# A change to a kernel

A Trainium2 kernel in raw Bass. Each change is traced through the code before it is run; then its result is given, and at the end why.

## The inputs

From the reference program:

~~~python
kernel_name = 'mk_flamingo_gated_d1_seqx_r8_43b7f8'
~~~

The reference program's inputs, by name, type and shape:

~~~text
x: float32 [32, 100, 128]
ctx_512: float32 [32, 1444, 64]
g_xattn: float32 [1]
g_ffn: float32 [1]
L0_xattn_Wq: float32 [128, 128]
L0_xattn_Wkv: float32 [256, 64]
L0_xattn_Wo: float32 [128, 128]
L0_ffn_wqkv: float32 [24, 128]
L0_ffn_w1: float32 [8, 704, 128]
L0_ffn_w2: float32 [8, 128, 352]
~~~

## The kernel

This version passes the check below. Parts that the changes do not touch are left out, as marked.

~~~python
from contextlib import ExitStack
import numpy as np
import concourse.bass as bass
from concourse import mybir
F32 = mybir.dt.float32
BF16 = mybir.dt.bfloat16
ALU = mybir.AluOpType
ACT = mybir.ActivationFunctionType
AX = mybir.AxisListType
B, NQ, D = 32, 100, 128
NK, L = 1444, 64
H, HD = 16, 8
NP = H // 2
E, F = 8, 352
EPS = 1e-5
SCALE = HD ** -0.5
LOWEST = -3.0e38
KT = -(-NK // 128)
ROWS = H * NQ
RT = -(-ROWS // 128)
CH = [482, 482, 480]
CO = [0, 482, 964]
NC = len(CH)
SM = RT * NC
UNITS = 2 * KT
HW = ROWS // 2
PW = 2 * NQ
KPART = [0, 0, 0, 1, 1, 2]
QPART = [0, 1, 2, 0, 1, 0]
UROWS = len(KPART) * HD
KROWS = 2 * UROWS + 2
CB = 4
CT = CB * NQ
NCH = B // CB
FT = [(0, 128), (128, 128), (256, 96)]
DMA = 16
COPIES = 2 * len(KPART)
PLAN = [[("s", 1, n) for n in (2 * u, 2 * u + 1) if n < SM] for u in range(UNITS)]
PLAN[5].append(("o", -1, 0))
PLAN[8].append(("y", -1, 0))
for _n, _u in enumerate((12, 14, 16)):
    PLAN[_u].append(("k", 2, _n))
PLAN[20].append(("m", 1, 0))
for _n, _u in enumerate((21, 22, 23)):
    PLAN[_u].append(("v", 1, _n))
FIRST = [("k", 0, n) for n in range(NC)] + [("s", 0, n) for n in range(SM)] \
    + [("k", 1, n) for n in range(NC)] + [("m", 0, 0)] + [("v", 0, n) for n in range(NC)]
ALL = "skvmoy"
def kinds_of(i):
    return "skvm" if i == 0 else "svmoy" if i == B - 2 else "oy" if i == B - 1 else ALL
def uses_of(kinds):
    return [use for units in PLAN for use in units if use[0] in kinds]
def key_rows(t):
    return min(128, NK - 128 * t)
def score_rows(t):
    return min(128, ROWS - 128 * t)
def build(nc, x, ctx_t, g_x, g_f, wq_t, wk_t, wv_t, wo_t, wr_t, w1_t, w2_t,
          ident, head_mask, pick_num, pick_den, rank, out):
    with ExitStack() as stack:
        def sb(name, shape, dt=F32):
            return stack.enter_context(nc.sbuf_tensor(name, shape, dt))
        def sem(name):
            return stack.enter_context(nc.semaphore(name))
        xs = sb("xs", [NQ, B * D])
        q_part = sb("q_part", [128, 3, B * NQ], BF16)
        ctx = sb("ctx", [L, 2, NK])
        k_full = sb("k_full", [128, NK])
        k_rest = sb("k_rest", [128, NK])
        k_hi = sb("k_hi", [128, 2, NK], BF16)
        k_mid = sb("k_mid", [128, NK], BF16)
        k_lo = sb("k_lo", [128, NK], BF16)
        k_stack = sb("k_stack", [128, 2, NP, NK], BF16)
        q_stack = sb("q_stack", [KROWS, 2, RT * 128], BF16)
        v_ones = sb("v_ones", [128, 2, KT, NP, 32])
        probs = sb("probs", [128, 4, HW])
        q_block = sb("q_block", [128, 2, H, NQ], BF16)
        maxes = sb("maxes", [128, RT, NC])
        neg_max = sb("neg_max", [128, RT])
        max_row = sb("max_row", [RT, 2, 128], BF16)
# ... lines 80 to 82 left out
        xn = sb("xn", [NQ, 2, CT * D // NQ])
        wq = sb("wq", [D, D])
        wk = sb("wk", [L, D])
# ... lines 86 to 88 left out
        idn = sb("idn", [128, 128])
# ... lines 90 to 95 left out
        stats = sb("stats", [NQ, B * 6])
        mean = sb("mean", [NQ, B])
        rstd = sb("rstd", [NQ, B])
        tmp = sb("tmp", [NQ, 4, B])
        mixed = sb("mixed", [NQ, B, 3 * E])
        route = sb("route", [NQ, 8, B, E])
        pick = sb("pick", [NQ, 6, B])
        gates = sb("gates", [NQ, B * E])
        xt = probs[:].rearrange("p a b -> p (a b)")
        q_full = k_full[:, 0:2 * CT].rearrange("p (a n) -> p a n", a=2)
        q_rest = k_rest[:, 0:2 * CT].rearrange("p (a n) -> p a n", a=2)
        k_flat = k_stack[:].rearrange("p a b n -> p (a b n)").bitcast(F32)
        w1 = k_flat[:, 0:E * 2 * F]
        w2 = k_flat[:, E * 2 * F:E * (2 * F + len(FT) * D)].rearrange("p (e t d) -> p e t d", e=E, t=len(FT))
        v_flat = v_ones[:].rearrange("p a b c d -> p (a b c d)")
        outer = [v_flat[0:NQ, n * B * E * E:(n + 1) * B * E * E].rearrange("q (b i j) -> q b i j", b=B, i=E)
                 for n in range(3)]
# ... lines 113 to 115 left out
        ps = stack.enter_context(nc.psum_tensor("ps", [128, 8, 512], F32))
        RING, OB = 4, 7
        x_in = sem("x_in")
        const_in = sem("const_in")
        w_in = sem("w_in")
        ctx_in = [sem("ctx_in0"), sem("ctx_in1")]
        k_in = sem("k_in")
        q_in = sem("q_in")
        max_in = sem("max_in")
        cleared = sem("cleared")
        v_step = sem("v_step")
        a_step = sem("a_step")
        v_asks = sem("v_asks")
        tanh_done = sem("tanh_done")
        xn_ready = sem("xn_ready")
        xn_turned = sem("xn_turned")
        xt_ready = sem("xt_ready")
        q_made = sem("q_made")
        q_scaled = sem("q_scaled")
        q_split = sem("q_split")
        k_made = sem("k_made")
# ... lines 137 to 140 left out
        block_ready = sem("block_ready")
        sm_made = sem("sm_made")
        sm_taken = sem("sm_taken")
        neg_ready = sem("neg_ready")
# ... lines 145 to 154 left out
        y_added = sem("y_added")
# ... lines 156 to 161 left out
        e_added = sem("e_added")
        out_done = sem("out_done")
        block = stack.enter_context(nc.Block())
        def at(i, it, off):
            return i + off
        def ring_read(eng, kind, b, n):
            if kind == "s":
                eng.wait_ge(sm_taken, b * SM + n + 1)
            elif kind == "k":
                eng.wait_ge(k_taken, b * NC + n + 1)
            elif kind == "v":
                eng.wait_ge(v_taken, b * NC + n + 1)
            elif kind == "m":
                eng.wait_ge(row_ready, b * 2 + 2)
            elif kind == "o":
                eng.wait_ge(on_ready, b + 1)
            else:
                eng.wait_ge(y_added, b + 1)
        def batches(eng, body, last=B):
            for i in (0, 1):
                body(i, 0, i, kinds_of(i), kinds_of(i - 1) if i else None)
            with eng.Fori(1, B // 2 - 1) as it:
                for par in (0, 1):
                    body(it * 2 + par, it, par, ALL, ALL)
            for i in (B - 2, B - 1):
                body(i, i // 2, i % 2, kinds_of(i), kinds_of(i - 1))
        @block.sync
        def _(sp):
            step = CB * 2
            for n in range(0, B, step):
                sp.dma_start(xs[:, n * D:(n + step) * D].rearrange("q (b d) -> q b d", b=step),
                             x[n:n + step].rearrange("b q d -> q b d")).then_inc(x_in, DMA)
            for dst, src in ((idn, ident), (wq, wq_t), (wk, wk_t)):
                sp.dma_start(dst[:], src).then_inc(const_in, DMA)
            for b in (0, 1):
                sp.dma_start(ctx[:, b, :], ctx_t[b]).then_inc(ctx_in[b], DMA)
            for dst, src in ((hmask, head_mask), (wv, wv_t), (wo, wo_t), (wr, wr_t), (rnk, rank),
                             (pnum, pick_num), (pden, pick_den)):
                sp.dma_start(dst[:], src).then_inc(const_in, DMA)
            for n, g in enumerate((g_x, g_f)):
                sp.dma_start(g_in[:, n:n + 1], g.rearrange("(a b) -> a b", a=1).to_broadcast([NQ, 1])) \
                    .then_inc(const_in, DMA)
            def held(value):
                return value if isinstance(value, int) else sp.snap(sp.to_reg(value))
            def stacks(b, par, parts, tokens):
                sp.wait_ge(k_taken, parts)
                sp.wait_ge(k_parted, parts)
                for s, part in enumerate(KPART):
                    src = (k_hi[:, par, :], k_mid[:], k_lo[:])[part]
                    for u in (0, 1):
                        r = u * UROWS + s * HD
                        sp.dma_start(k_stack[r:r + HD, par, :, :], src[64 * u:64 * u + 64, :]).then_inc(k_in, DMA)
                for s, part in enumerate(QPART):
                    for u in (0, 1):
                        r = u * UROWS + s * HD
                        dst = q_stack[r:r + HD, par, 0:ROWS].rearrange("p (h n) -> p h n", h=NP)
                        sp.dma_start(dst[:, :, u * NQ:(u + 1) * NQ],
                                     q_part[64 * u:64 * u + 64, part, bass.ds(tokens, NQ)]).then_inc(q_in, DMA)
            def max_rows(par, parts):
                sp.wait_ge(row_ready, parts)
                for n in (0, 1):
                    dst = q_stack[2 * UROWS + n:2 * UROWS + n + 1, par, :].rearrange("p (t n) -> p t n", t=RT)
                    sp.dma_start(dst, max_row[:, n, :]).then_inc(max_in, DMA)
            sp.wait_ge(cleared, 6)
            sp.wait_ge(q_split, 3 * NCH)
            stacks(0, 0, NC, 0)
            max_rows(0, 2)
            def body(i, it, par, kinds, before):
                if "s" not in kinds:
                    return
                units, copies, copied = held(i * UNITS), held((i + 1) * (COPIES * DMA)), held((i + 1) * (2 * DMA))
                parts, tokens, turned = held((i + 2) * NC), held((i + 1) * NQ), held((i + 2) * 2)
                if "k" in kinds:
                    done, first = held((i + 1) * NC), held((i + 2) * (L * NK))
                    src = ctx_t.rearrange("b l k -> (b l k)")[bass.ds(first, L * NK)].rearrange("(l k) -> l k", l=L)
                    sp.wait_ge(v_made, done)
                if "o" in kinds:
                    sp.wait_ge(st_made, units)
                sp.wait_ge(k_in, copies)
                sp.wait_ge(q_in, copies)
                stacks(i + 1, 1 - par, parts, tokens)
                if "k" in kinds:
                    sp.dma_start(ctx[:, par, :], src).then_inc(ctx_in[par], DMA)
                sp.wait_ge(max_in, copied)
                max_rows(1 - par, turned)
            batches(sp, body)
            sp.wait_ge(st_made, B * UNITS)
            sp.dma_start(w1, w1_t).then_inc(w_in, DMA)
            for t, (f0, fr) in enumerate(FT):
                sp.dma_start(w2[0:fr, :, t, :], w2_t[:, f0:f0 + fr, :].rearrange("e f d -> f e d")).then_inc(w_in, DMA)
            with sp.Fori(0, NCH) as c:
                sp.wait_ge(e_added, c * E + E)
                sp.dma_start(out[bass.ds(c * CB, CB)].rearrange("b q d -> q b d"),
                             xs[:, bass.ds(c * (CB * D), CB * D)].rearrange("q (b d) -> q b d", b=CB)) \
                    .then_inc(out_done, DMA)
            sp.wait_ge(out_done, NCH * DMA)
        @block.gpsimd
        def _(pool):
            pool.memset(q_stack[:], 0.0).then_inc(cleared, 1)
            pool.memset(maxes[:], 0.0).then_inc(cleared, 1)
            pool.memset(v_ones[:, :, :, :, 2 * HD:32], 1.0).then_inc(cleared, 1)
            pool.wait_ge(cleared, 3)
            pool.memset(v_ones[:, :, KT - 1, :, :], 0.0).then_inc(cleared, 1)
            pool.wait_ge(cleared, 4)
            pool.memset(v_ones[0:key_rows(KT - 1), :, KT - 1, :, 2 * HD:32], 1.0).then_inc(cleared, 1)
            pool.memset(k_stack[2 * UROWS:KROWS, :, :, :], 1.0).then_inc(cleared, 1)
            def block_q(b, par):
                q = q_part[:, 0, bass.ds(b * NQ, NQ)]
                pool.tensor_tensor(q_block[:, par, :, :], q.unsqueeze(1).to_broadcast([128, H, NQ]),
                                   hmask[:].unsqueeze(2).to_broadcast([128, H, NQ]), ALU.mult).then_inc(block_ready, 1)
            def part_k(b, par):
                pool.wait_ge(k_taken, (b + 1) * NC)
                if not (isinstance(b, int) and b == 0):
                    pool.wait_ge(k_in, b * COPIES * DMA)
                pool.tensor_tensor(k_mid[:], k_full[:], k_hi[:, par, :], ALU.subtract).then_inc(k_parted, 1)
                pool.tensor_tensor(k_rest[:], k_full[:], k_hi[:, par, :], ALU.subtract).then_inc(k_parted, 1)
                pool.wait_ge(k_parted, b * 3 + 2)
                pool.tensor_tensor(k_lo[:], k_rest[:], k_mid[:], ALU.subtract).then_inc(k_parted, 1)
            pool.wait_ge(const_in, DMA * 12)
            pool.wait_ge(q_split, 3 * NCH)
            block_q(0, 0)
            block_q(1, 1)
            part_k(0, 0)
            part_k(1, 1)
            def body(i, it, par, kinds, before):
                if "k" in kinds:
                    pool.wait_ge(sm_made, (i + 1) * SM)
                    block_q(i + 2, par)
                    part_k(i + 2, par)
            batches(pool, body)
        @block.scalar
        def _(act):
            act.wait_ge(const_in, DMA * 12)
            act.wait_ge(cleared, 6)
            act.activation(g_tanh[:], g_in[:], ACT.Tanh).then_inc(tanh_done, 1)
            def root(phase):
                act.wait_ge(v_asks, 1 if phase == 0 else 2)
                act.activation(tmp[:, 3, :], tmp[:, 2, :], ACT.Sqrt).then_inc(a_step, 1)
            def take_xt(phase, c):
                act.wait_ge(xn_turned, phase * NCH + c + 1)
                act.activation(xt[:, c * CT:(c + 1) * CT], ps[:, c % 2, 0:CT], ACT.Copy).then_inc(xt_ready, 1)
            root(0)
            for c in range(NCH):
                take_xt(0, c)
                if c >= 2:
                    act.wait_ge(q_split, 3 * (c - 1))
                act.wait_ge(q_made, c + 1)
                act.activation(q_full[:, c % 2, :], ps[:, 2 + c % 2, 0:CT], ACT.Copy, scale=SCALE).then_inc(q_scaled, 1)
            def take_k(b, it, par, n, bank):
                act.wait_ge(k_made, b * NC + n + 1)
                if n == 0 and not isinstance(b, int) or n == 0 and b >= 1:
                    act.wait_ge(k_parted, b * 3)
                if n == 0 and (not isinstance(b, int) or b >= 2):
                    act.wait_ge(sm_made, (b - 1) * SM)
                    act.wait_ge(k_in, (b - 1) * COPIES * DMA)
                if n == 0 and isinstance(b, int) and b == 0:
                    act.wait_ge(q_split, 3 * NCH)
                src = ps[:, bank, 0:CH[n]]
                act.activation(k_full[:, CO[n]:CO[n] + CH[n]], src, ACT.Copy)
                act.activation(k_hi[:, par, CO[n]:CO[n] + CH[n]], src, ACT.Copy).then_inc(k_taken, 1)
            def take_v(b, par, n, bank):
                act.wait_ge(v_made, b * NC + n + 1)
                if n == 0 and (not isinstance(b, int) or b >= 2):
                    act.wait_ge(pv_done, (b - 1) * UNITS)
                full = sum(key_rows(t) == 128 for t in range(4 * n, 4 * n + 4))
                src = ps[:, bank, :].rearrange("p (t h c) -> p t h c", t=4, h=NP)
                dst = v_ones[:, par, 4 * n:4 * n + 4, :, 0:2 * HD]
                last = act.activation(dst[:, 0:full], src[:, 0:full], ACT.Copy)
                if full < 4:
                    r = key_rows(KT - 1)
                    last = act.activation(dst[0:r, full], src[0:r, full], ACT.Copy)
                last.then_inc(v_taken, 1)
            n_use = 0
            for kind, b, n in FIRST:
                if kind == "k":
                    take_k(b, 0, b % 2, n, RING + n_use % 3)
                elif kind == "v":
                    take_v(b, b % 2, n, RING + n_use % 3)
                n_use += 1
            used = [n_use]
            def copy_o(b, last=False):
                act.wait_ge(pv_done, (b + 1) * UNITS)
                if not isinstance(b, int) or b >= 1:
                    act.wait_ge(nd_made, b)
                act.activation(o_sum[:], ps[:, OB, 0:4 * NQ], ACT.Copy).then_inc(o_copied, 1)
            def body(i, it, par, kinds, before):
                for u in range(UNITS):
                    act.wait_ge(st_made, i * UNITS + u + 1)
                    if not isinstance(i, int) or i * UNITS + u >= 4:
                        act.wait_ge(pv_done, i * UNITS + u - 3)
                    r = key_rows(u // 2)
                    act.activation(probs[0:r, u % 4, :].rearrange("p (a n) -> p a n", a=2),
                                   ps[0:r, 2 * (u % 2):2 * (u % 2) + 2, 0:CT], ACT.Exp).then_inc(exp_done, 1)
                    if u == 1 and "o" in kinds:
                        copy_o(i - 1)
                    for kind, off, n in PLAN[u]:
                        if kind in kinds:
                            bank = RING + used[0] % 3
                            used[0] += 1
                            if kind == "k":
                                take_k(i + off, it, par, n, bank)
                            elif kind == "v":
                                take_v(i + off, 1 - par, n, bank)
# ... lines 365 to 369 left out
            for g in range(2):
                act.wait_ge(mixed_made, g + 1)
                act.activation(mixed[:, g * B // 2:(g + 1) * B // 2, :],
                               ps[0:NQ, 2 + g, 0:B // 2 * 3 * E].rearrange("q (b e) -> q b e", b=B // 2),
                               ACT.Copy).then_inc(mixed_taken, 1)
            act.wait_ge(v_asks, 3)
            act.activation(outer[1], outer[0], ACT.Exp).then_inc(a_step, 1)
            act.wait_ge(v_asks, 4)
            act.activation(pick[:, 3, :], pick[:, 2, :], ACT.Exp).then_inc(a_step, 1)
            def silus(c, e, first):
                for t, (f0, fr) in enumerate(FT):
                    n = (c * E + e) * len(FT) + t
                    act.wait_ge(h_made, n + 1)
                    if not (first and e == 0):
                        act.wait_ge(h_ready, n - 2)
                    act.activation(silu[0:fr, t, :], ps[0:fr, 2 * t, 0:CT], ACT.Silu).then_inc(silu_done, 1)
            for e in range(E):
                silus(0, e, True)
# ... lines 388 to 391 left out
        def _(dve):
            steps = [0]
            def step(ins):
                ins.then_inc(v_step, 1)
                steps[0] += 1
                dve.wait_ge(v_step, steps[0])
            def norm(phase):
                with dve.Fori(0, B) as b:
                    dve.bn_stats(stats[:, bass.ds(b * 6, 6)], xs[:, bass.ds(b * D, D)]).then_inc(v_step, 1)
                steps[0] += B
                dve.wait_ge(v_step, steps[0])
                st = stats[:].rearrange("q (b s) -> q s b", s=6)
                step(dve.tensor_tensor(tmp[:, 0, :], st[:, 1, :], st[:, 4, :], ALU.add))
                step(dve.tensor_scalar(mean[:], tmp[:, 0, :], 0.5, None, ALU.mult))
                step(dve.tensor_tensor(tmp[:, 1, :], st[:, 1, :], st[:, 4, :], ALU.subtract))
                step(dve.tensor_tensor(tmp[:, 0, :], tmp[:, 1, :], tmp[:, 1, :], ALU.mult))
                step(dve.scalar_tensor_tensor(tmp[:, 1, :], tmp[:, 0, :], D / 4, st[:, 2, :], ALU.mult, ALU.add))
                step(dve.tensor_tensor(tmp[:, 0, :], tmp[:, 1, :], st[:, 5, :], ALU.add))
                dve.tensor_scalar(tmp[:, 2, :], tmp[:, 0, :], 1.0 / D, EPS, ALU.mult, ALU.add).then_inc(v_asks, 1)
                dve.wait_ge(a_step, 1 if phase == 0 else 2)
                step(dve.reciprocal(tmp[:, 0, :], tmp[:, 3, :]))
                step(dve.tensor_tensor(tmp[:, 1, :], tmp[:, 0, :], tmp[:, 0, :], ALU.mult))
                step(dve.tensor_tensor(tmp[:, 3, :], tmp[:, 1, :], tmp[:, 2, :], ALU.mult))
                step(dve.tensor_scalar(tmp[:, 1, :], tmp[:, 3, :], -0.5, 1.5, ALU.mult, ALU.add))
                step(dve.tensor_tensor(rstd[:], tmp[:, 0, :], tmp[:, 1, :], ALU.mult))
            def norm_chunk(phase, c):
                n = phase * NCH + c
                if n >= 2:
                    dve.wait_ge(xn_turned, n - 1)
                dst = xn[:, c % 2, :].rearrange("q (b d) -> q b d", b=CB)
                src = xs[:, c * CB * D:(c + 1) * CB * D].rearrange("q (b d) -> q b d", b=CB)
                of = slice(c * CB, (c + 1) * CB)
                step(dve.tensor_tensor(dst, src, mean[:, of].unsqueeze(2).to_broadcast([NQ, CB, D]), ALU.subtract))
                dve.tensor_tensor(dst, dst, rstd[:, of].unsqueeze(2).to_broadcast([NQ, CB, D]), ALU.mult) \
                    .then_inc(xn_ready, 1)
            def split_q(c):
                of = slice(c * CT, (c + 1) * CT)
                dve.wait_ge(q_scaled, c + 1)
                full, rest = q_full[:, c % 2, :], q_rest[:, c % 2, :]
                dve.tensor_copy(q_part[:, 0, of], full).then_inc(q_split, 1)
                dve.wait_ge(q_split, 3 * c + 1)
                step(dve.tensor_tensor(rest, full, q_part[:, 0, of], ALU.subtract))
                dve.tensor_copy(q_part[:, 1, of], rest).then_inc(q_split, 1)
                dve.wait_ge(q_split, 3 * c + 2)
                dve.tensor_tensor(q_part[:, 2, of], rest, q_part[:, 1, of], ALU.subtract).then_inc(q_split, 1)
            dve.wait_ge(x_in, (B // CB // 2) * DMA)
            norm(0)
            for c in range(NCH):
                norm_chunk(0, c)
                if c >= 1:
                    split_q(c - 1)
            split_q(NCH - 1)
            def take_max(b, n, bank):
                t, c = n // NC, n % NC
                r = score_rows(t)
                dve.wait_ge(sm_made, b * SM + n + 1)
                dve.tensor_reduce(maxes[0:r, t, c:c + 1], ps[0:r, bank, 0:CH[c]], AX.X, ALU.max).then_inc(sm_taken, 1)
                if n == SM - 1:
                    dve.wait_ge(sm_taken, b * SM + SM)
                    dve.tensor_reduce(neg_max[:], maxes[:], AX.X, ALU.max, negate=True).then_inc(neg_ready, 1)
            def part_max(b, bank):
                dve.wait_ge(max_turned, b + 1)
                if not isinstance(b, int) or b >= 1:
                    dve.wait_ge(max_in, b * 2 * DMA)
                dve.tensor_copy(max_row[:, 0, :], ps[0:RT, bank, 0:128]).then_inc(row_ready, 1)
                dve.wait_ge(row_ready, b * 2 + 1)
                dve.tensor_tensor(max_row[:, 1, :], ps[0:RT, bank, 0:128], max_row[:, 0, :], ALU.subtract) \
                    .then_inc(row_ready, 1)
            def divide(b, bank):
                dve.wait_ge(nd_made, b + 1)
                dve.reciprocal(den_inv[:], ps[:, bank, 0:NQ]).then_inc(inv_ready, 1)
                dve.wait_ge(inv_ready, b + 1)
                if not isinstance(b, int) or b >= 1:
                    dve.wait_ge(y_made, b)
                dve.tensor_tensor(o_norm[:], ps[:, bank, 128:128 + NQ], den_inv[:], ALU.mult).then_inc(on_ready, 1)
            def add_y(b, bank):
                dve.wait_ge(y_made, b + 1)
                row = xs[:, bass.ds(b * D, D)]
                dve.scalar_tensor_tensor(row, ps[0:NQ, bank, 0:D], g_tanh[:, 0:1], row, ALU.mult, ALU.add) \
                    .then_inc(y_added, 1)
            dve.wait_ge(cleared, 6)
            dve.wait_ge(tanh_done, 1)
            used = [0]
            def take(kind, b, n):
                bank = RING + used[0] % 3
                used[0] += 1
                if kind == "s":
                    take_max(b, n, bank)
                elif kind == "m":
                    part_max(b, bank)
                elif kind == "o":
                    divide(b, bank)
                elif kind == "y":
                    add_y(b, bank)
            for kind, b, n in FIRST:
                take(kind, b, n)
            def body(i, it, par, kinds, before):
                for kind, off, n in uses_of(kinds):
                    take(kind, i + off, n)
            batches(dve, body)
            take("o", B - 1, 0)
            take("y", B - 1, 0)
            dve.wait_ge(y_added, B)
            norm(1)
            for c in range(NCH):
                norm_chunk(1, c)
            dve.wait_ge(mixed_taken, 2)
            q, k, v = (mixed[:, :, n * E:(n + 1) * E] for n in range(3))
            wide = [NQ, B, E, E]
# ... lines 501 to 512 left out
            def over_e(t):
                return t.unsqueeze(2).to_broadcast([NQ, B, E])
            def best(values, chosen, top):
                step(dve.tensor_reduce(top, values, AX.X, ALU.max))
                step(dve.tensor_tensor(route[:, 4, :, :], values, over_e(top), ALU.is_equal))
                step(dve.tensor_tensor(route[:, 5, :, :], route[:, 4, :, :],
                                       rnk[:].unsqueeze(1).to_broadcast([NQ, B, E]), ALU.mult))
                step(dve.tensor_reduce(pick[:, 4, :], route[:, 5, :, :], AX.X, ALU.max))
                step(dve.tensor_tensor(chosen, route[:, 5, :, :], over_e(pick[:, 4, :]), ALU.is_equal))
            best(logits, route[:, 1, :, :], pick[:, 0, :])
            step(dve.scalar_tensor_tensor(route[:, 3, :, :], route[:, 1, :, :], LOWEST, logits, ALU.mult, ALU.add))
            best(route[:, 3, :, :], route[:, 2, :, :], pick[:, 1, :])
            dve.tensor_tensor(pick[:, 2, :], pick[:, 1, :], pick[:, 0, :], ALU.subtract).then_inc(v_asks, 1)
            dve.wait_ge(a_step, 4)
            step(dve.tensor_scalar(pick[:, 4, :], pick[:, 3, :], 1.0, None, ALU.add))
# ... lines 528 to 534 left out
            def gate_h(c, e, first):
                for t, (f0, fr) in enumerate(FT):
                    s = c * E + e
                    dve.wait_ge(silu_done, s * len(FT) + t + 1)
                    if t == 0 and not (first and e < 2):
                        dve.wait_ge(e_made, s - 1)
                    dve.tensor_tensor(hid[0:fr, e % 2, t, :], silu[0:fr, t, :], ps[0:fr, 2 * t + 1, 0:CT], ALU.mult) \
                        .then_inc(h_ready, 1)
            def add_expert(c, e, first):
                s = c * E + e
                dve.wait_ge(e_made, s + 1)
                if not (first and e == 0):
                    dve.wait_ge(e_added, s)
                for t in range(CB):
                    row = xs[:, bass.ds(c * (CB * D) + t * D, D)]
                    ins = dve.scalar_tensor_tensor(row, ps[0:NQ, 6 + e % 2, t * D:(t + 1) * D],
                                                   gates[:, bass.ds(c * (CB * E) + (t * E + e), 1)], row,
                                                   ALU.mult, ALU.add)
                ins.then_inc(e_added, 1)
            def experts(c, first):
                for e in range(E):
                    gate_h(c, e, first)
                    if e:
                        add_expert(c, e - 1, first)
                    elif not first:
                        add_expert(c - 1, E - 1, first)
# ... lines 561 to 565 left out
        def _(pe):
            def turn_chunk(phase, c):
                pe.wait_ge(xn_ready, phase * NCH + c + 1)
                if phase or c >= 2:
                    pe.wait_ge(xt_ready, phase * NCH + c - 1)
                for t in range(CB):
                    mm = pe.transpose(ps[:, c % 2, t * NQ:(t + 1) * NQ], xn[:, c % 2, t * D:(t + 1) * D],
                                      idn[0:NQ, 0:NQ])
                mm.then_inc(xn_turned, 1)
            def make_q(c):
                pe.wait_ge(xt_ready, c + 1)
                if c >= 2:
                    pe.wait_ge(q_scaled, c - 1)
                pe.matmul(ps[:, 2 + c % 2, 0:CT], wq[:], xt[:, c * CT:(c + 1) * CT], start=True, stop=True) \
                    .then_inc(q_made, 1)
            pe.wait_ge(const_in, DMA * 12)
            for c in range(NCH):
                turn_chunk(0, c)
                if c >= 1:
                    make_q(c - 1)
            make_q(NCH - 1)
            def make_k(b, it, par, n, bank):
                if n == 0:
                    pe.wait_ge(ctx_in[par], (it + 1) * DMA)
                pe.matmul(ps[:, bank, 0:CH[n]], wk[:], ctx[:, par, CO[n]:CO[n] + CH[n]], start=True, stop=True) \
                    .then_inc(k_made, 1)
            def make_v(par, n, bank):
                for t in range(4 * n, 4 * n + 4):
                    r = key_rows(t)
                    mm = pe.matmul(ps[0:r, bank, (t % 4) * D:(t % 4 + 1) * D], ctx[:, par, t * 128:t * 128 + r],
                                   wv[:], start=True, stop=True)
                mm.then_inc(v_made, 1)
            def make_scores(b, par, n, bank):
                t, c = n // NC, n % NC
                r = score_rows(t)
                if t == 0:
                    pe.wait_ge(k_taken, b * NC + c + 1)
                if n == 0:
                    pe.wait_ge(block_ready, b + 1)
                rows = q_block[:, par, :, :].rearrange("p h n -> p (h n)")[:, t * 128:t * 128 + r]
                pe.matmul(ps[0:r, bank, 0:CH[c]], rows, k_hi[:, par, CO[c]:CO[c] + CH[c]],
                          start=True, stop=True).then_inc(sm_made, 1)
            def turn_max(b, bank):
                pe.wait_ge(neg_ready, b + 1)
                pe.transpose(ps[0:RT, bank, 0:128], neg_max[:], idn[:]).then_inc(max_turned, 1)
            def gather(b, bank):
                pe.wait_ge(o_copied, b + 1)
                for pick_, at_ in ((pden, 0), (pnum, 128)):
                    for n in range(4):
                        mm = pe.matmul(ps[:, bank, at_:at_ + NQ], pick_[:, n, :], o_sum[:, n * NQ:(n + 1) * NQ],
                                       start=(n == 0), stop=(n == 3))
                mm.then_inc(nd_made, 1)
            def make_y(b, bank):
                pe.wait_ge(on_ready, b + 1)
                pe.matmul(ps[0:NQ, bank, 0:D], o_norm[:], wo[:], start=True, stop=True).then_inc(y_made, 1)
            def make(kind, b, it, par, n, bank):
                if kind == "s":
                    make_scores(b, par, n, bank)
                elif kind == "k":
                    make_k(b, it, par, n, bank)
                elif kind == "v":
                    make_v(par, n, bank)
                elif kind == "m":
                    turn_max(b, bank)
                elif kind == "o":
                    gather(b, bank)
                else:
                    make_y(b, bank)
            used = [0]
            for n_use, (kind, b, n) in enumerate(FIRST):
                if n_use >= 3:
                    ring_read(pe, *FIRST[n_use - 3])
                make(kind, b, 0, b % 2, n, RING + n_use % 3)
            used[0] = len(FIRST)
            def scores(i, par, u):
                t, half = u // 2, u % 2
                r = key_rows(t)
                if u == 0:
                    pe.wait_ge(k_in, (i + 1) * COPIES * DMA)
                    pe.wait_ge(q_in, (i + 1) * COPIES * DMA)
                    pe.wait_ge(max_in, (i + 1) * 2 * DMA)
                if not isinstance(i, int) or i * UNITS + u >= 2:
                    pe.wait_ge(exp_done, i * UNITS + u - 1)
                for n in range(4):
                    hp = 4 * half + n
# ... lines 651 to 654 left out
            def product(i, par, u):
                t, half = u // 2, u % 2
                pe.wait_ge(exp_done, i * UNITS + u + 1)
                if u == 0:
                    pe.wait_ge(v_taken, (i + 1) * NC)
                    if not isinstance(i, int) or i >= 1:
                        pe.wait_ge(o_copied, i)
                for n in range(4):
                    mm = pe.matmul(ps[32 * n:32 * n + 32, OB, half * PW:(half + 1) * PW],
                                   v_ones[:, par, t, 4 * half + n, :], probs[:, u % 4, n * PW:(n + 1) * PW],
                                   start=(u == 0), stop=(t == KT - 1), skip_group_check=True)
                mm.then_inc(pv_done, 1)
            def body(i, it, par, kinds, before):
                uses = uses_of(kinds)
                past = [(k, o - 1, n) for k, o, n in uses_of(before)[-3:]] if before else \
                    [(k, o, n) for k, o, n in FIRST[-3:]]
                line = past + uses
                if len(line) < len(past) + 1:
                    line = past
                at_use = [3]
                for u in range(UNITS):
                    scores(i, par, u)
                    if u >= 2:
                        product(i, par, u - 2)
                    elif not isinstance(i, int) or i >= 1:
                        product(i - 1, 1 - par, UNITS - 2 + u)
                    for kind, off, n in PLAN[u]:
                        if kind in kinds:
                            k_, o_, n_ = line[at_use[0] - 3]
                            ring_read(pe, k_, i + o_, n_)
                            make(kind, i + off, it + 1, par if kind == "k" else 1 - par, n, RING + used[0] % 3)
                            at_use[0] += 1
                            used[0] += 1
            batches(pe, body)
            for u in (UNITS - 2, UNITS - 1):
                product(B - 1, 1, u)
            ring_read(pe, "v", B - 1, NC - 1)
# ... lines 692 to 694 left out
            def mix(c):
                pe.wait_ge(xt_ready, NCH + c + 1)
                for b in range(c * CB, (c + 1) * CB):
                    n = b % (B // 2)
                    mm = pe.matmul(ps[0:NQ, 2 + b // (B // 2), n * 3 * E:(n + 1) * 3 * E],
                                   xt[:, b * NQ:(b + 1) * NQ], wr[:], start=True, stop=True)
                if c % (NCH // 2) == NCH // 2 - 1:
                    mm.then_inc(mixed_made, 1)
# ... lines 703 to 706 left out
            mix(NCH - 1)
            pe.wait_ge(w_in, (1 + len(FT)) * DMA)
            pe.wait_ge(mixed_taken, 2)
            pe.wait_ge(y_added, B)
            def first_product(c, e, first):
                for t, (f0, fr) in enumerate(FT):
                    n = (c * E + e) * len(FT) + t
                    if not (first and e == 0):
                        pe.wait_ge(h_ready, n - 2)
                    for half in (0, 1):
                        at_ = e * 2 * F + half * F + f0
                        mm = pe.matmul(ps[0:fr, 2 * t + half, 0:CT], w1[:, at_:at_ + fr],
                                       xt[:, bass.ds(c * CT, CT)], start=True, stop=True)
                    mm.then_inc(h_made, 1)
            def second_product(c, e, first):
                s = c * E + e
                pe.wait_ge(h_ready, (s + 1) * len(FT))
                if not (first and e < 2):
                    pe.wait_ge(e_added, s - 1)
                for m in range(CB):
                    for t, (f0, fr) in enumerate(FT):
                        mm = pe.matmul(ps[0:NQ, 6 + e % 2, m * D:(m + 1) * D],
                                       hid[0:fr, e % 2, t, m * NQ:(m + 1) * NQ], w2[0:fr, e, t, :],
                                       start=(t == 0), stop=(t == len(FT) - 1))
                mm.then_inc(e_made, 1)
            def experts(c, first):
                for e in range(E):
                    first_product(c, e, first)
                    if e:
                        second_product(c, e - 1, first)
                    elif not first:
                        second_product(c - 1, E - 1, first)
# ... lines 739 to 742 left out
_OUT = (B, NQ, D)
def kernel(x, ctx_512, g_xattn, g_ffn, L0_xattn_Wq, L0_xattn_Wkv, L0_xattn_Wo, L0_ffn_wqkv, L0_ffn_w1, L0_ffn_w2):
    import concourse.bacc as _bacc
    from concourse.bass_utils import run_bass_kernel_spmd as _run
    def turned(a, *axes):
        return np.ascontiguousarray(np.transpose(a, axes or None))
# ... lines 749 to 760 left out
    arrays = {
# ... lines 762 to 775 left out
        "rank": np.tile(np.arange(E, 0, -1, dtype=np.float32), (NQ, 1)),
    }
    nc = _bacc.Bacc("TRN2", target_bir_lowering=False, num_devices=1)
    args = [nc.dram_tensor(f"in_{k}", a.shape, mybir.dt.from_np(a.dtype), kind="ExternalInput").ap()
            for k, a in arrays.items()]
    args.append(nc.dram_tensor("out", _OUT, F32, kind="ExternalOutput").ap())
# ... lines 782 to 785 left out
~~~

## The check

Each version is built for the chip and then run in the instruction-level simulator with its race detector on. The run must end, and the outputs must be finite and agree with the reference within bounds. A version can fail by a data race, a semaphore race, a deadlock, NaN or inf, wrong values, a read of memory that it has not written, or a refusal by the build. The simulator fills memory that was never written with NaN and refuses most reads of bytes that still belong to an earlier tile.

## Change 1, to the kernel above

~~~diff
--- before.py
+++ after.py
@@ -35,19 +35,23 @@
 FT = [(0, 128), (128, 128), (256, 96)]
 DMA = 16
 COPIES = 2 * len(KPART)
-PLAN = [[("s", 1, n) for n in (2 * u, 2 * u + 1) if n < SM] for u in range(UNITS)]
-PLAN[5].append(("o", -1, 0))
-PLAN[8].append(("y", -1, 0))
-for _n, _u in enumerate((12, 14, 16)):
-    PLAN[_u].append(("k", 2, _n))
-PLAN[20].append(("m", 1, 0))
-for _n, _u in enumerate((21, 22, 23)):
-    PLAN[_u].append(("v", 1, _n))
-FIRST = [("k", 0, n) for n in range(NC)] + [("s", 0, n) for n in range(SM)] \
-    + [("k", 1, n) for n in range(NC)] + [("m", 0, 0)] + [("v", 0, n) for n in range(NC)]
-ALL = "skvmoy"
+AHEAD = 13
+PLAN = [[] for _ in range(UNITS)]
+for _u, _use in ((2, ("k", 2, 0)), (4, ("k", 2, 1)), (6, ("k", 2, 2)), (7, ("o", -1, 0)), (10, ("y", -1, 0)),
+                 (17, ("m", 1, 0)), (19, ("v", 1, 0)), (20, ("v", 1, 1)), (22, ("v", 1, 2))):
+    PLAN[_u].append(_use)
+_n = AHEAD
+for _u in range(UNITS):
+    while len(PLAN[_u]) < 2:
+        PLAN[_u].insert(0, ("s", 1, _n) if _n < SM else ("t", 2, _n - SM))
+        _n += 1
+assert _n == SM + AHEAD
+FIRST = [("k", 0, n) for n in range(NC)] + [("s", 0, n) for n in range(SM)] + [("k", 1, n) for n in range(NC)] \
+    + [("m", 0, 0)] + [("s", 1, n) for n in range(4)] + [("v", 0, n) for n in range(NC)] \
+    + [("s", 1, n) for n in range(4, AHEAD)]
+ALL = "skvmoyt"
 def kinds_of(i):
-    return "skvm" if i == 0 else "svmoy" if i == B - 2 else "oy" if i == B - 1 else ALL
+    return "skvmt" if i == 0 else "svmoy" if i == B - 2 else "oy" if i == B - 1 else ALL
 def uses_of(kinds):
     return [use for units in PLAN for use in units if use[0] in kinds]
 def key_rows(t):
@@ -70,6 +74,8 @@
         k_mid = sb("k_mid", [128, NK], BF16)
         k_lo = sb("k_lo", [128, NK], BF16)
         k_stack = sb("k_stack", [128, 2, NP, NK], BF16)
+        q_full = sb("q_full", [128, 2, CT])
+        q_rest = sb("q_rest", [128, 2, CT])
         q_stack = sb("q_stack", [KROWS, 2, RT * 128], BF16)
         v_ones = sb("v_ones", [128, 2, KT, NP, 32])
         probs = sb("probs", [128, 4, HW])
@@ -102,8 +108,6 @@
         pick = sb("pick", [NQ, 6, B])
         gates = sb("gates", [NQ, B * E])
         xt = probs[:].rearrange("p a b -> p (a b)")
-        q_full = k_full[:, 0:2 * CT].rearrange("p (a n) -> p a n", a=2)
-        q_rest = k_rest[:, 0:2 * CT].rearrange("p (a n) -> p a n", a=2)
         k_flat = k_stack[:].rearrange("p a b n -> p (a b n)").bitcast(F32)
         w1 = k_flat[:, 0:E * 2 * F]
         w2 = k_flat[:, E * 2 * F:E * (2 * F + len(FT) * D)].rearrange("p (e t d) -> p e t d", e=E, t=len(FT))
@@ -127,6 +131,7 @@
         a_step = sem("a_step")
         v_asks = sem("v_asks")
         tanh_done = sem("tanh_done")
+        stats_ready = sem("stats_ready")
         xn_ready = sem("xn_ready")
         xn_turned = sem("xn_turned")
         xt_ready = sem("xt_ready")
@@ -165,7 +170,7 @@
         def at(i, it, off):
             return i + off
         def ring_read(eng, kind, b, n):
-            if kind == "s":
+            if kind in "st":
                 eng.wait_ge(sm_taken, b * SM + n + 1)
             elif kind == "k":
                 eng.wait_ge(k_taken, b * NC + n + 1)
@@ -188,13 +193,13 @@
         @block.sync
         def _(sp):
             step = CB * 2
+            for dst, src in ((idn, ident), (wq, wq_t), (wk, wk_t)):
+                sp.dma_start(dst[:], src).then_inc(const_in, DMA)
+            sp.dma_start(ctx[:, 0, :], ctx_t[0]).then_inc(ctx_in[0], DMA)
             for n in range(0, B, step):
                 sp.dma_start(xs[:, n * D:(n + step) * D].rearrange("q (b d) -> q b d", b=step),
                              x[n:n + step].rearrange("b q d -> q b d")).then_inc(x_in, DMA)
-            for dst, src in ((idn, ident), (wq, wq_t), (wk, wk_t)):
-                sp.dma_start(dst[:], src).then_inc(const_in, DMA)
-            for b in (0, 1):
-                sp.dma_start(ctx[:, b, :], ctx_t[b]).then_inc(ctx_in[b], DMA)
+            sp.dma_start(ctx[:, 1, :], ctx_t[1]).then_inc(ctx_in[1], DMA)
             for dst, src in ((hmask, head_mask), (wv, wv_t), (wo, wo_t), (wr, wr_t), (rnk, rank),
                              (pnum, pick_num), (pden, pick_den)):
                 sp.dma_start(dst[:], src).then_inc(const_in, DMA)
@@ -211,6 +216,8 @@
                     for u in (0, 1):
                         r = u * UROWS + s * HD
                         sp.dma_start(k_stack[r:r + HD, par, :, :], src[64 * u:64 * u + 64, :]).then_inc(k_in, DMA)
+                if isinstance(b, int) and b == 0:
+                    sp.wait_ge(q_split, 1)
                 for s, part in enumerate(QPART):
                     for u in (0, 1):
                         r = u * UROWS + s * HD
@@ -223,9 +230,9 @@
                     dst = q_stack[2 * UROWS + n:2 * UROWS + n + 1, par, :].rearrange("p (t n) -> p t n", t=RT)
                     sp.dma_start(dst, max_row[:, n, :]).then_inc(max_in, DMA)
             sp.wait_ge(cleared, 6)
-            sp.wait_ge(q_split, 3 * NCH)
             stacks(0, 0, NC, 0)
             max_rows(0, 2)
+            sp.wait_ge(q_split, NCH)
             def body(i, it, par, kinds, before):
                 if "s" not in kinds:
                     return
@@ -278,11 +285,12 @@
                 pool.wait_ge(k_parted, b * 3 + 2)
                 pool.tensor_tensor(k_lo[:], k_rest[:], k_mid[:], ALU.subtract).then_inc(k_parted, 1)
             pool.wait_ge(const_in, DMA * 12)
-            pool.wait_ge(q_split, 3 * NCH)
+            part_k(0, 0)
+            pool.wait_ge(q_scaled, 1)
             block_q(0, 0)
             block_q(1, 1)
-            part_k(0, 0)
             part_k(1, 1)
+            pool.wait_ge(q_scaled, NCH)
             def body(i, it, par, kinds, before):
                 if "k" in kinds:
                     pool.wait_ge(sm_made, (i + 1) * SM)
@@ -300,13 +308,19 @@
             def take_xt(phase, c):
                 act.wait_ge(xn_turned, phase * NCH + c + 1)
                 act.activation(xt[:, c * CT:(c + 1) * CT], ps[:, c % 2, 0:CT], ACT.Copy).then_inc(xt_ready, 1)
-            root(0)
-            for c in range(NCH):
-                take_xt(0, c)
+            def take_first(uses):
+                for n_use, (kind, b, n) in enumerate(uses):
+                    if kind == "k":
+                        take_k(b, 0, b % 2, n, RING + n_use % 3)
+                    elif kind == "v":
+                        take_v(b, b % 2, n, RING + n_use % 3)
+            def take_q(c):
                 if c >= 2:
-                    act.wait_ge(q_split, 3 * (c - 1))
+                    act.wait_ge(q_split, c - 1)
                 act.wait_ge(q_made, c + 1)
-                act.activation(q_full[:, c % 2, :], ps[:, 2 + c % 2, 0:CT], ACT.Copy, scale=SCALE).then_inc(q_scaled, 1)
+                src = ps[:, 2 + c % 2, 0:CT]
+                act.activation(q_full[:, c % 2, :], src, ACT.Copy, scale=SCALE)
+                act.activation(q_part[:, 0, c * CT:(c + 1) * CT], src, ACT.Copy, scale=SCALE).then_inc(q_scaled, 1)
             def take_k(b, it, par, n, bank):
                 act.wait_ge(k_made, b * NC + n + 1)
                 if n == 0 and not isinstance(b, int) or n == 0 and b >= 1:
@@ -314,8 +328,6 @@
                 if n == 0 and (not isinstance(b, int) or b >= 2):
                     act.wait_ge(sm_made, (b - 1) * SM)
                     act.wait_ge(k_in, (b - 1) * COPIES * DMA)
-                if n == 0 and isinstance(b, int) and b == 0:
-                    act.wait_ge(q_split, 3 * NCH)
                 src = ps[:, bank, 0:CH[n]]
                 act.activation(k_full[:, CO[n]:CO[n] + CH[n]], src, ACT.Copy)
                 act.activation(k_hi[:, par, CO[n]:CO[n] + CH[n]], src, ACT.Copy).then_inc(k_taken, 1)
@@ -331,14 +343,15 @@
                     r = key_rows(KT - 1)
                     last = act.activation(dst[0:r, full], src[0:r, full], ACT.Copy)
                 last.then_inc(v_taken, 1)
-            n_use = 0
-            for kind, b, n in FIRST:
-                if kind == "k":
-                    take_k(b, 0, b % 2, n, RING + n_use % 3)
-                elif kind == "v":
-                    take_v(b, b % 2, n, RING + n_use % 3)
-                n_use += 1
-            used = [n_use]
+            take_first(FIRST[:NC])
+            root(0)
+            for c in range(NCH):
+                take_xt(0, c)
+                if c >= 1:
+                    take_q(c - 1)
+            take_q(NCH - 1)
+            take_first([("", 0, 0)] * NC + FIRST[NC:])
+            used = [len(FIRST)]
             def copy_o(b, last=False):
                 act.wait_ge(pv_done, (b + 1) * UNITS)
                 if not isinstance(b, int) or b >= 1:
@@ -396,10 +409,7 @@
                 steps[0] += 1
                 dve.wait_ge(v_step, steps[0])
             def norm(phase):
-                with dve.Fori(0, B) as b:
-                    dve.bn_stats(stats[:, bass.ds(b * 6, 6)], xs[:, bass.ds(b * D, D)]).then_inc(v_step, 1)
-                steps[0] += B
-                dve.wait_ge(v_step, steps[0])
+                dve.wait_ge(stats_ready, (phase + 1) * B)
                 st = stats[:].rearrange("q (b s) -> q s b", s=6)
                 step(dve.tensor_tensor(tmp[:, 0, :], st[:, 1, :], st[:, 4, :], ALU.add))
                 step(dve.tensor_scalar(mean[:], tmp[:, 0, :], 0.5, None, ALU.mult))
@@ -418,23 +428,23 @@
                 n = phase * NCH + c
                 if n >= 2:
                     dve.wait_ge(xn_turned, n - 1)
-                dst = xn[:, c % 2, :].rearrange("q (b d) -> q b d", b=CB)
-                src = xs[:, c * CB * D:(c + 1) * CB * D].rearrange("q (b d) -> q b d", b=CB)
-                of = slice(c * CB, (c + 1) * CB)
-                step(dve.tensor_tensor(dst, src, mean[:, of].unsqueeze(2).to_broadcast([NQ, CB, D]), ALU.subtract))
-                dve.tensor_tensor(dst, dst, rstd[:, of].unsqueeze(2).to_broadcast([NQ, CB, D]), ALU.mult) \
-                    .then_inc(xn_ready, 1)
+                for t in range(CB):
+                    b = c * CB + t
+                    ins = dve.tensor_scalar(xn[:, c % 2, t * D:(t + 1) * D], xs[:, b * D:(b + 1) * D],
+                                            mean[:, b:b + 1], rstd[:, b:b + 1], ALU.subtract, ALU.mult)
+                ins.then_inc(xn_ready, 1)
             def split_q(c):
                 of = slice(c * CT, (c + 1) * CT)
                 dve.wait_ge(q_scaled, c + 1)
                 full, rest = q_full[:, c % 2, :], q_rest[:, c % 2, :]
-                dve.tensor_copy(q_part[:, 0, of], full).then_inc(q_split, 1)
-                dve.wait_ge(q_split, 3 * c + 1)
                 step(dve.tensor_tensor(rest, full, q_part[:, 0, of], ALU.subtract))
-                dve.tensor_copy(q_part[:, 1, of], rest).then_inc(q_split, 1)
-                dve.wait_ge(q_split, 3 * c + 2)
+                step(dve.tensor_copy(q_part[:, 1, of], rest))
                 dve.tensor_tensor(q_part[:, 2, of], rest, q_part[:, 1, of], ALU.subtract).then_inc(q_split, 1)
+            def statistics(b):
+                dve.bn_stats(stats[:, bass.ds(b * 6, 6)], xs[:, bass.ds(b * D, D)]).then_inc(stats_ready, 1)
             dve.wait_ge(x_in, (B // CB // 2) * DMA)
+            with dve.Fori(0, B) as b:
+                statistics(b)
             norm(0)
             for c in range(NCH):
                 norm_chunk(0, c)
@@ -469,13 +479,15 @@
                 row = xs[:, bass.ds(b * D, D)]
                 dve.scalar_tensor_tensor(row, ps[0:NQ, bank, 0:D], g_tanh[:, 0:1], row, ALU.mult, ALU.add) \
                     .then_inc(y_added, 1)
+                dve.wait_ge(y_added, b + 1)
+                statistics(b)
             dve.wait_ge(cleared, 6)
             dve.wait_ge(tanh_done, 1)
             used = [0]
             def take(kind, b, n):
                 bank = RING + used[0] % 3
                 used[0] += 1
-                if kind == "s":
+                if kind in "st":
                     take_max(b, n, bank)
                 elif kind == "m":
                     part_max(b, bank)
@@ -491,7 +503,6 @@
             batches(dve, body)
             take("o", B - 1, 0)
             take("y", B - 1, 0)
-            dve.wait_ge(y_added, B)
             norm(1)
             for c in range(NCH):
                 norm_chunk(1, c)
@@ -578,12 +589,6 @@
                     pe.wait_ge(q_scaled, c - 1)
                 pe.matmul(ps[:, 2 + c % 2, 0:CT], wq[:], xt[:, c * CT:(c + 1) * CT], start=True, stop=True) \
                     .then_inc(q_made, 1)
-            pe.wait_ge(const_in, DMA * 12)
-            for c in range(NCH):
-                turn_chunk(0, c)
-                if c >= 1:
-                    make_q(c - 1)
-            make_q(NCH - 1)
             def make_k(b, it, par, n, bank):
                 if n == 0:
                     pe.wait_ge(ctx_in[par], (it + 1) * DMA)
@@ -619,7 +624,7 @@
                 pe.wait_ge(on_ready, b + 1)
                 pe.matmul(ps[0:NQ, bank, 0:D], o_norm[:], wo[:], start=True, stop=True).then_inc(y_made, 1)
             def make(kind, b, it, par, n, bank):
-                if kind == "s":
+                if kind in "st":
                     make_scores(b, par, n, bank)
                 elif kind == "k":
                     make_k(b, it, par, n, bank)
@@ -632,7 +637,14 @@
                 else:
                     make_y(b, bank)
             used = [0]
+            pe.wait_ge(const_in, DMA * 12)
             for n_use, (kind, b, n) in enumerate(FIRST):
+                if n_use == NC:
+                    for c in range(NCH):
+                        turn_chunk(0, c)
+                        if c >= 1:
+                            make_q(c - 1)
+                    make_q(NCH - 1)
                 if n_use >= 3:
                     ring_read(pe, *FIRST[n_use - 3])
                 make(kind, b, 0, b % 2, n, RING + n_use % 3)
@@ -682,7 +694,7 @@
                         if kind in kinds:
                             k_, o_, n_ = line[at_use[0] - 3]
                             ring_read(pe, k_, i + o_, n_)
-                            make(kind, i + off, it + 1, par if kind == "k" else 1 - par, n, RING + used[0] % 3)
+                            make(kind, i + off, it + 1, par if kind in "kt" else 1 - par, n, RING + used[0] % 3)
                             at_use[0] += 1
                             used[0] += 1
             batches(pe, body)
~~~

### Trace

1. Hunks in order.
- PLAN, FIRST, ALL and kinds_of: AHEAD=13, new kind "t", new unit positions.
- q_full and q_rest become own SBUF tensors; their aliases on k_full and k_rest go.
- New semaphore stats_ready; ring_read treats "t" as "s".
- sync: input DMAs reordered, q_split waits become 1 and NCH.
- gpsimd: part_k(0,0) first, then q_scaled waits 1 and NCH.
- scalar: the first K copies precede root(0); take_q writes q_full and q_part part 0; take_k loses its q_split wait.
- vector: bn_stats counted by stats_ready and repeated in add_y; norm_chunk is four tensor_scalar per chunk; split_q gives one q_split; the y_added B wait goes.
- tensor: the turn/make_q phase sits at n_use == NC; "t" uses par.

2. Plan arithmetic. SM = 13*3 = 39, UNITS = 24, so 48 places, 9 fixed, 39 filled. _n runs 13..51 and ends at 52 = SM+13, so the assert holds. Uses of s per unit: 2,2,1,2,1,2,1,1,2,2,1,2,2,2,2 give 25 after unit 14. Unit 15 holds s38 and t0, unit 16 t1, t2, unit 17 [t3, m]. Units 18..23 hold t4..t12, with v at 19, 20, 22. Thus m follows s38.

3. Coverage of batches. FIRST gives batch 0 all 39 and batch 1 n=0..12. Trip 0 gives batch 1 n=13..38 and batch 2 n=0..12. Trip 29 gives batch 31 n=0..12; trip 30, without k and t, gives batch 31 n=13..38. sm_made and sm_taken therefore rise in the order b*SM+n+1 everywhere.

4. Ring banks. len(FIRST) = 3+39+3+1+4+3+9 = 62. Trip 0 has 46 uses, trip 1 48, the traced Fori pair 96, trip 30 32, trip 31 2. 96 is divisible by 3, so runtime repetition keeps banks. The total is 286; the former 49+46+48+96+45+2 is also 286, so the tail starts on the same bank. Scalar counts every kind in kinds, t included. For trip 0 `past` is s 10..12 of batch 1; for ALL it is t10, t11, t12 with offset 1, giving b = i+1, correct. Trip 30 ends in v0, v1, v2, so the tail's `ring_read(pe, "v", B - 1, NC - 1)` is still the use three before o of batch 31. Left-out lines 692 to 694 are not judged.

5. Can t scores read q_block or k_hi too early? t0 in trip i waits block_ready i+3, and t0..t2 wait k_taken (i+2)*NC+c+1. block_q(i+2) waits sm_made (i+1)*SM, all reads of the same parity by batch i. take_k(i+2) waits the same count, plus k_parted and k_in for the other readers. A middle trip i=10: t of batch 12 uses parity 0, k at units 2, 4, 6 also parity 0. `par if kind in "kt"` selects it. Closed.

6. Does k at unit 2 make a cycle? It needs ctx_in from sync body i. That body waits v_made (i+1)*NC and st_made i*UNITS, both from trip i-1, then k_in/q_in of stacks(i), then k_taken and k_parted for batch i+1, also from k in trip i-1. Only after the ctx DMA does it wait for row_ready (i+2)*2 at unit 17. part_k(i+1) needs k_in of stacks(i), issued in body i-1 before max_rows(i). Nothing points forward. At i=0 ctx_in[0] must reach 32, and the DMA for batch 2 waits v_made 3 from FIRST.

7. Prologue. const_in is 3+7+2 = 12 DMAs. Tensor makes k(0), scalar takes it before root(0); vector needs only x_in = 4*16 before v_asks. Then turn c, make_q c-1 pair with take_xt c, take_q c-1 and norm_chunk c, split_q c-1: the same rotation on three engines. part_k(0,0) frees k_full; part_k(1,1) waits k_in 192 from stacks(0), which precedes the q_split wait. No loop.

8. q buffers. take_q(c) for c=2 waits q_split 1, the last reader of slot 0. q_scaled is on the second scalar copy; that queue is strict FIFO, as the Trainium skill's PSUM page has it, and take_k uses the same form. split_q waits q_scaled c+1 before reading both. block_q(0) and (1) read tokens 0..199 of chunk 0, covered by q_scaled 1; stacks(0) by q_split 1; stacks(1) by q_split 8. Later tokens follow q_scaled 8 and q_split 8.

9. Sync no longer waits for every q split before stacks(0). Might scores(0, u=1) write banks 2 and 3 while scalar still reads make_q(6) or (7)? Tensor's FIRST uses after k(1) wait on k_taken 4..6; scalar issues those copies after take_q(7) on its FIFO. Banks 0 and 1 are released by xt_ready 8 in make_q(7). Probs, aliased by xt, is read by make_q before any exp, since q_made is consumed first. Closed by the ring_read of k(1).

10. maxes: s38 triggers `tensor_reduce(neg_max[:], maxes[:]...)`, and t0 then writes maxes[:,0,0:1] with no wait on neg_ready; formerly part_max's max_turned came between. This is a write after read on the vector engine alone. The VectorE page says the next op does not start until the pipe empties; its warning concerns read after write only. The reader has consumed maxes before t0 writes. The values stay right, because neg_max excludes t0. neg_max itself is rewritten only after part_max waits max_turned.

11. Statistics. Fori gives 32, norm(0) waits 32; add_y gives 32 more, norm(1) waits 64. Each bn_stats follows `wait_ge(y_added, b + 1)`, so its row has landed, and this also covers the removed y_added B wait. Phase 0 reads of stats ended under step waits. v_step loses both the B increments and the B added to steps[0], so counts agree.

12. norm_chunk: the two [NQ,1] scalars are both fp32 in SBUF from partition 0, sharing the dtype as needed; subtract then mult equals the former pair. mean and rstd are behind step waits. The slot is guarded by xn_turned n-1, and the increment rides the last of four ordered ops.

13. Output side and timing of o, y: gather at unit 7 needs copy_o from u==1; y at 10 follows divide in each queue. product(i,0) still waits o_copied i. v at 19 waits pv_done i*UNITS, complete after unit 1.

14. Space grows by 2*3200 = 6400 B. Printed tensors come to roughly 188 kB before that, against 208 KiB; the left-out tensors prevent a full total, though the visible room is ample.

15. Weighing: no count, bank or parity is found wrong. The riskiest new access is t0's write to maxes behind the reduce that reads it, closed by the vector engine's in-order start after the pipe empties; next is banks 2 and 3, closed by ring_read on k_taken. The forecast is a pass, with residual doubt on the maxes reuse and on unseen space.

Verdict before the run: it passes the check (chance of passing: 82 in 100).

### Result

The version failed with a data race.

~~~text
RaceCondition: Single-core race (core 0)
READ(q_block) without proper synchronization with prior op WRITE(q_block) which is Pool instruction #24, but this READ is only synchronized with Pool instructions through #20.
Prior Instruction I-525 :  PL TensorTensor wait:S[sm_made]>=78 out=[dt.bfloat16@q_block_set+1600:[[3200, 128], [1, 1600]]] in=[dt.bfloat16@q_part_set+300:[[9600, 128], [0, 16], [1, 100]], dt.bfloat16@hmask_set:[[16, 128], [1, 16], [0, 100]]] op=AluOpType.mult  update:S[block_ready]++1
Current Instruction I-3664 :  PE Matmult wait:S[sm_taken]>=77 out=[dt.float32@ps_set+2560:[[4096, 64], [1, 480]]] in=[dt.bfloat16@k_hi_set+2408:[[2888, 128], [1, 480]], dt.bfloat16@q_block_set+3136:[[3200, 128], [1, 64]]] start_tensor_calc=True stop_tensor_calc=True tile_size=(128, 64) tile_position=(0, 0)  update:S[sm_made]++1
~~~

## Trying a fix

The Pool write is `block_q(3, 1)`, which trusts `sm_made` >= 78. The PE read, at column 1536 of parity 1 and 480 wide, is batch 1's n=38; its `sm_taken` >= 77 names n=37 as three uses back. `PLAN[_u].insert(0, ...)` causes this: filling an empty unit puts the later use first, so unit 14 is s37, s36 and unit 15 is t0, s38. Batch 2's t0 then makes count 78 before s38 has read `q_block`. Counts b*SM+n+1 mislead the ring too, and t0 enters `maxes` before batch 1's reduce. A repair can restore ascending order ahead of the fixed use, in the one list that all engines follow. In that order t0 directly overwrites `maxes` behind the `neg_max` reduce; a wait on `neg_ready` orders it.

~~~diff
--- before.py
+++ after.py
@@ -43,7 +43,7 @@
 _n = AHEAD
 for _u in range(UNITS):
-    while len(PLAN[_u]) < 2:
-        PLAN[_u].insert(0, ("s", 1, _n) if _n < SM else ("t", 2, _n - SM))
-        _n += 1
+    _fill = [("s", 1, n) if n < SM else ("t", 2, n - SM) for n in range(_n, _n + 2 - len(PLAN[_u]))]
+    PLAN[_u] = _fill + PLAN[_u]
+    _n += len(_fill)
 assert _n == SM + AHEAD
 FIRST = [("k", 0, n) for n in range(NC)] + [("s", 0, n) for n in range(SM)] + [("k", 1, n) for n in range(NC)] \
@@ -459,5 +459,6 @@
                 if n == SM - 1:
                     dve.wait_ge(sm_taken, b * SM + SM)
-                    dve.tensor_reduce(neg_max[:], maxes[:], AX.X, ALU.max, negate=True).then_inc(neg_ready, 1)
+                dve.tensor_reduce(neg_max[:], maxes[:], AX.X, ALU.max, negate=True).then_inc(neg_ready, 1)
+                dve.wait_ge(neg_ready, b + 1)
             def part_max(b, bank):
                 dve.wait_ge(max_turned, b + 1)
~~~

Units 14, 15 and 16 become s36 s37, s38 t0 and t1 t2, so count 78 arrives only with batch 1's last read, and ring counts match their uses. Places, banks and the assert stay unchanged. The added wait counts one reduce per batch, already issued on that queue, so it closes no cycle. A later fault in the reordered prologue or the steady loop may have been hidden, since the run stopped early; a pass is likelier than not. Chance of passing: 80 in 100.

The patched version failed with a data race.

~~~text
RaceCondition: Single-core race (core 0)
READ(maxes) without proper synchronization with prior op WRITE(maxes) which is DVE instruction #101, but this READ is only synchronized with DVE instructions through #99.
Prior Instruction I-1798 : DVE TensorReduce wait:S[sm_made]>=1 out=[dt.float32@maxes_set:[[39, 128], [1, 1]]] in=[dt.float32@ps_set+2048:[[4096, 128], [1, 482]]] op=AluOpType.max axis=AxisListType.X  update:S[sm_taken]++1
Current Instruction I-1799 : DVE TensorReduce out=[dt.float32@neg_max_set:[[13, 128], [1, 13]]] in=[dt.float32@maxes_set:[[39, 128], [3, 13], [1, 3]]] op=AluOpType.max axis=AxisListType.X negate=True  update:S[neg_ready]++1
~~~

### A second try, on top of the first

The first try's cause is not refuted, but its patch fell short: it set `dve.tensor_reduce(neg_max[:], ...)` and the new wait at the indentation of `if n == SM - 1:`, outside that branch. This run stops before the reordered plan can be judged. In the message, DVE #101, with `sm_made` >= 1, is batch 0's s0 writing column 0 of `maxes`. The next instruction reads all 39 columns into `neg_max` and carries no wait, because `dve.wait_ge(sm_taken, b * SM + SM)` stayed inside the branch, which n=0 does not take. Synchronization reaches only #99, the stepped `tensor_copy` of the last `split_q`. Both lines have to stand under the `if`, after the `sm_taken` wait, so that one reduce per batch follows all 39 maxima.

~~~diff
--- before.py
+++ after.py
@@ -459,6 +459,6 @@
                 if n == SM - 1:
                     dve.wait_ge(sm_taken, b * SM + SM)
-                dve.tensor_reduce(neg_max[:], maxes[:], AX.X, ALU.max, negate=True).then_inc(neg_ready, 1)
-                dve.wait_ge(neg_ready, b + 1)
+                    dve.tensor_reduce(neg_max[:], maxes[:], AX.X, ALU.max, negate=True).then_inc(neg_ready, 1)
+                    dve.wait_ge(neg_ready, b + 1)
             def part_max(b, bank):
                 dve.wait_ge(max_turned, b + 1)
~~~

The reduce again runs only for n=38, after `sm_taken` reaches b*39+39, and `neg_ready` again rises once per batch, which `turn_max` expects. The wait behind it orders t0's write to `maxes`, and waits only on a reduce already issued. The ascending fill from the first try stays and lets batch 1's s38 precede t0. What remains is a fault in the steady loop or tail that neither stopped run reached, so a pass is likely but not sure. Chance of passing: 80 in 100.

The patched version passed the check.

The pass confirms the ascending fill and the restored branch together. The patched version was not run on a chip. It cures the fault and keeps the whole change. The `neg_ready` wait gives up issuing t0's take behind an unfinished reduce; no run tested whether it is needed. The first try's "in the one list that all engines follow" is false: only the scalar, vector and tensor bodies read PLAN. Its "480 wide" does not describe the read of `q_block`, which is 64 columns wide in the message; 480 is the width of the `k_hi` operand, which marks the third column chunk and so n=38. The `insert(0, ...)` fill stands in no other printed place.

## Why change 1 failed

A `wait_ge` tests only how many increments came, not which uses made them. A total stands for a whole batch only if the tensor queue makes that batch's scores before any later one. The earlier kernel's PLAN listed its scores ascending and had no "t" use, so the order held. On a chip the engines are ordered only by semaphores, so a real overwrite is possible; its effect on the output was not run.

The trace in hindsight. Step 2 went wrong in order, not in count: "Unit 15 holds s38 and t0, unit 16 t1, t2" lists the entries ascending and does not run `insert(0, ...)` twice on an empty list. Its "unit 17 [t3, m]" and "m follows s38" are true. One pass over unit 0 gives [s14, s13].

Step 3 built on it: `sm_made` does not rise in the order b*SM+n+1. Step 5 then took sm_made (i+1)*SM to cover "all reads of the same parity by batch i", which t0 breaks.

Step 10 has the order backwards for the failing version. It becomes right in the patched version, where t0 does follow the reduce. There the trace would rest on the pipe drain alone, though the VectorE page adds that a next op that is not held starts earlier; the patched version puts a wait there.

Step 4's last three uses for ALL are false too: they are v2, t12, t11 as built, and v2, t11, t12 in the patched version. Its bank counts stand. The conclusion of step 15 on counts falls with step 2. The trace named no fault.

To carry over. When a schedule list is rebuilt by code and semaphore totals stand for "all of this batch", write out the generated list for an empty and for the boundary unit, then check which use makes each awaited total.
